# A change to a kernel

A Trainium2 kernel in raw Bass. Each change is traced through the code before it is run; then its result is given, and at the end why.

## The inputs

From the reference program:

~~~python
kernel_name = 'mk_xattn_ffn_d1_seqx_r4_23e59d'
~~~

The reference program's inputs, by name, type and shape:

~~~text
x: float32 [8, 256, 256]
ctx_768: float32 [8, 256, 192]
L0_xattn_Wq: float32 [256, 256]
L0_xattn_Wk: float32 [256, 192]
L0_xattn_Wv: float32 [256, 192]
L0_xattn_Wo: float32 [256, 256]
L0_xattn_bo: float32 [256]
L0_ffn_gw: float32 [256, 32]
L0_ffn_gb: float32 [32]
L0_ffn_w1: float32 [32, 256, 128]
L0_ffn_b1: float32 [32, 128]
L0_ffn_w3: float32 [32, 256, 128]
L0_ffn_b3: float32 [32, 128]
L0_ffn_w2: float32 [32, 128, 256]
L0_ffn_b2: float32 [32, 256]
L0_ffn_sw1: float32 [256, 256]
L0_ffn_sb1: float32 [256]
L0_ffn_sw3: float32 [256, 256]
L0_ffn_sb3: float32 [256]
L0_ffn_sw2: float32 [256, 256]
L0_ffn_sb2: float32 [256]
~~~

## The kernel

This version passes the check below. Parts that the changes do not touch are left out, as marked.

~~~python
from contextlib import ExitStack
import concourse.bass as bass
from concourse import mybir
F32 = mybir.dt.float32
F32R = mybir.dt.float32r
BF16 = mybir.dt.bfloat16
I32 = mybir.dt.int32
U16 = mybir.dt.uint16
U32 = mybir.dt.uint32
ALU = mybir.AluOpType
ACT = mybir.ActivationFunctionType
X = mybir.AxisListType.X
P = 128
BATCHES, LQ, D = 8, 256, 256
DKV = 192
HEADS, HD = 4, 64
TOKENS = BATCHES * LQ
TPB = LQ // P
TILES = TOKENS // P
KD = D // P
KC = DKV // 2
EXPERTS, INTER, TOPK = 32, 128, 4
GROUPS, GSIZE, TOPG = 8, 4, 4
SHARED = 2 * INTER
KS = SHARED // P
EPS = 1e-5
REGION = P + TOKENS
DISPATCH_ROWS = EXPERTS * REGION
ROW = D + 2 * EXPERTS
UNROLL = 6
HALF_STEP = UNROLL // 2
SLOT_TILES = -(-((TOKENS * TOPK + EXPERTS * (P - 1)) // P) // UNROLL) * UNROLL
LAST = SLOT_TILES // UNROLL - 1
LEAST = -(-(TOKENS * TOPK // P) // UNROLL) - 2
OUT_ROWS = TOKENS
SHARES = TOPK * TOKENS
IDLE = HALF_STEP - 1
GROUPED = (4, 4, 4, 2, 1, 1)
HALVES = 2
HALF = TILES // HALVES
SIXTH = 10923
MARK = 9.0
ABSENT = -5.0
PAD = EXPERTS // 2
WHOLE = 3
STEP_COUNT = 25
BODIES = SLOT_TILES // UNROLL
WORD_MAX = 0x7FFF7FFF
RSQRT_MAGIC = 0x5F3759DF
class Steps:
    def __init__(self, eng, sem):
        self.eng, self.sem, self.base, self.n, self.at = eng, sem, 0, 0, {}
    def body(self, base):
        self.base, self.n, self.at = base, 0, {}
    def did(self, ins, name):
        ins.then_inc(self.sem, 1)
        self.n += 1
        self.at[name] = self.n
    def count(self, name):
        return self.base + self.at[name]
    def need(self, name):
        self.eng.wait_ge(self.sem, self.count(name))
    def need_apart(self, name, other):
        nth = self.count(name)
        if not isinstance(nth, int):
            nth = self.eng.snap(self.eng.to_reg(nth), min_val=1)
        self.eng.wait_ge(other, 1)
        self.eng.wait_ge(self.sem, nth)
def spread(ap, axis, n):
    ap = ap.unsqueeze(axis)
    shape = list(ap.shape)
    shape[axis] = n
    return ap.to_broadcast(shape)
def product3(pe, y, stationary, moving, start, stop):
    for n, (w, x) in enumerate(((0, 0), (0, 1), (1, 0))):
        ins = pe.matmul(y, stationary[w], moving[x], start=start and n == 0, stop=stop and n == 2)
    return ins
def run_slots(eng, steps, slot, begin=lambda i, final=0: None):
    more, whole = steps
    assert LEAST * UNROLL >= 8
    begin(0)
    for u in range(-2, UNROLL):
        slot(0, u)
    with eng.Fori(1, LAST) as i:
        with eng.If(i < more + LEAST):
            begin(i)
            for u in range(UNROLL):
                slot(i, u)
    begin(more, UNROLL)
    with eng.If(whole < more):
        for u in range(HALF_STEP + 3):
            slot(more, u, HALF_STEP)
    with eng.Else():
        for u in range(UNROLL + 3):
            slot(more, u, UNROLL)
def values(eng, regs, row, last):
    eng.load(regs, row)
    return [eng.snap(r, min_val=0, max_val=last) for r in regs]
def steps_of(eng, steps):
    return [eng.value_load(steps[0:1, n:n + 1], min_val=0, max_val=LAST - LEAST) for n in range(2)]
class TileExperts:
    def __init__(self, eng, words, name, ahead=False):
        self.eng, self.words, self.ahead = eng, words, ahead
        self.at = {n: eng.alloc_register(f"{name}{n + 1}") for n in range(-1, 1 + ahead)}
        self.held = {}
    def move(self, to, of):
        self.eng.reg_mov(self.at[to], self.at[of])
        self.held[to] = self.eng.snap(self.at[to], min_val=0, max_val=WORD_MAX)
    def load(self, to, row):
        self.held[to], = values(self.eng, [self.at[to]], self.words[0:1, bass.ds(row, 1)], WORD_MAX)
    def begin(self, i, final=0):
        row, first = i + LEAST if final else i, isinstance(i, int) and i == 0
# ... lines 113 to 120 left out
    def of(self, u, d):
        n = u + d
        return (self.held[n // UNROLL] >> (16 * (n % UNROLL // 3) + 5 * (n % 3))) & (EXPERTS - 1)
def lies(i, u, d, final):
    return not (isinstance(i, int) and i * UNROLL + u + d < 0) and not (final and u + d >= final)
def ring(i, u, d, final):
    past = LEAST if final else 0
    return i * UNROLL + (past * UNROLL + u + d), (u + d) % UNROLL, i + (past + (u + d) // UNROLL)
def build(nc, a, out):
    with ExitStack() as ctx:
        def sb(name, shape, dt=F32):
            return ctx.enter_context(nc.sbuf_tensor(name, shape, dt))
        places = {}
        def slab(name, size):
            room = sb(name, [P, size])
            places[name] = nc.sbuf_base - 4 * size
            return room
        def within(name, shape, place, first):
            return nc.alloc_sbuf_tensor_at(name, [P, *shape], F32R, offset=places[place] + 4 * first)
        def sem(name):
            return ctx.enter_context(nc.semaphore(name))
        dispatch = nc.dram_tensor("dispatch", [DISPATCH_ROWS + IDLE * P, ROW], F32, kind="Internal").ap()
        shares = nc.dram_tensor("shares", [SHARES + (EXPERTS + IDLE) * P, D], F32, kind="Internal").ap()
        W13 = KD * 2 * INTER
        EC = EXPERTS // BATCHES
        WALL = W13 + D
# ... lines 147 to 163 left out
        PARTS = (0, 32, 64)
        ident = sb("ident", [P, P])
# ... lines 166 to 172 left out
        earlier = sb("earlier", [P, P], BF16)
        ones = sb("ones", [P, P], BF16)
        iota_e = sb("iota_e", [P, EXPERTS])
        region0 = sb("region0", [P, EXPERTS])
# ... lines 177 to 215 left out
        E_X_CHUNKS = -(-UNROLL * ROW // (KD * LQ))
# ... lines 217 to 259 left out
        FILL = 4
        gsum2 = sb("gsum2", [P, TPB, GROUPS + FILL])
        gtop = sb("gtop", [P, TPB, FILL + 8])
        gkept = sb("gkept", [P, TPB, GROUPS + FILL])
        masked = sb("masked", [P, TPB, EXPERTS + FILL])
        top = sb("top", [P, TPB, FILL + 8])
        marked = sb("marked", [P, TPB, EXPERTS + FILL])
        picked = slab("picked", TPB * EXPERTS * 4)
        chosen = sb("chosen", [P, TPB, EXPERTS], BF16)
        base = sb("base", [P, EXPERTS])
        rowof = sb("rowof", [P, TPB, EXPERTS])
        rows_own = sb("rows_own", [P, TPB, EXPERTS])
        rowtop = sb("rowtop", [P, TPB, 8])
        chosenT = sb("chosenT", [EXPERTS, TPB, P], BF16)
        slot_now = sb("slot_now", [P, 2, TPB * TOPK], U32)
        cnt = nc.alloc_sbuf_tensor_at("cnt", [P, 3, PAD + EXPERTS], F32, offset=places["bo"])
        cnti = nc.alloc_sbuf_tensor_at("cnti", [P, EXPERTS], I32, offset=places["bo"] + 4 * 3 * (PAD + EXPERTS))
        cols = nc.alloc_sbuf_tensor_at("cols", [P, 4], F32, offset=places["bo"] + 4 * (3 * PAD + 4 * EXPERTS))
        table = nc.alloc_sbuf_tensor_at("table", [1, 2, P], I32, offset=places["picked"])
        packed = nc.alloc_sbuf_tensor_at("packed", [1, 2 * BODIES + 2], U16, offset=places["picked"])
        begun = nc.alloc_sbuf_tensor_at("begun", [1, 2 * (LAST - LEAST)], F32, offset=places["bo"] + 4 * (3 * PAD + 4 * EXPERTS) + 32)
        begun_sums = sb("begun_sums", [1, 2])
        steps = sb("steps", [1, 2], I32)
        share_tiles = nc.alloc_sbuf_tensor_at("share_tiles", [1, TOPK - 1, UNROLL], F32, offset=places["bo"] + 4 * (3 * PAD + 4 * EXPERTS) + 96)
        sixths = nc.alloc_sbuf_tensor_at("sixths", [1, TOPK - 1, UNROLL], I32, offset=places["bo"] + 4 * (3 * PAD + 4 * EXPERTS) + 192)
        share_landed = nc.alloc_sbuf_tensor_at("share_landed", [1, (TOPK - 1) * UNROLL], I32, offset=places["picked"] + 256)
        packing = sb("packing", [P, 2 * BODIES + 2])
        e_number = nc.alloc_sbuf_tensor_at("e_number", [P, UNROLL], U32, offset=places["work"] + 4 * (2048 + 8))
        psS = ctx.enter_context(nc.psum_tensor("psS", [P, 4, 512], F32))
        psF = ctx.enter_context(nc.psum_tensor("psF", [P, 3, 512], F32))
        psG = ctx.enter_context(nc.psum_tensor("psG", [P, 512], F32))
        names = """x0_in x1_in x2_in xr_in wk_in wv_in wq_in wo_in gate_in bias_in shared_in w_in
            consts v_steps p_steps padding_ready
            norm1 xn_ready xnT_psum xnT_ready q_psum k_psum v_psum q_ready k_ready v_ready
            scores_psum nmax_ready probs_ready prcp_ready wide_ready turned_psum turned_ready pT_psum pT_ready attT_psum
            attT_ready proj_psum bias_split x1_ready xn2_ready xn2T_psum xn2T_ready xn2T_kept
            gate_psum gate_max gate_exp chosen_ready chosenT_psum chosenT_ready rank_psum rank_taken slots_ready
            cw_kept steps_ready table_cols table_psum table_ready padding_in
            sh_psum sh_silu sh_ready cw_copied cwT_psum cwT_ready sh_out_psum sh_added
            wkv_rounded wkv_split ctx_rounded ctx_split
            weights_rounded weights_split chunk_rounded chunk_split hs_split
            ew_ready exT_psum exT_ready eh_psum eg_ready em_ready ey_psum
            meta_copied shares_landed y_summed out_done""".split()
        s = {n: sem(n) for n in names}
        scattered = sem("scattered")
        ctx_in = [sem(f"ctx_in{i}") for i in range(2)]
        stats_ready = [sem(f"stats_ready{j}") for j in range(TPB)]
        rows_in = [sem(f"rows_in{r}") for r in range(UNROLL)]
        ey_ready = [sem(f"ey_ready{r}") for r in range(UNROLL)]
        added = [sem(f"added{r}") for r in range(UNROLL)]
        plane_in = [[sem(f"plane_in{k}_{h}") for h in range(HALVES)] for k in range(TOPK - 1)]
        shares_in = [sem(f"shares_in{g}") for g in range(len(GROUPED))]
        CONSTS = 14
        def wait_apart(eng, semaphore, value):
            eng.wait_ge(s["consts"], 1)
            eng.wait_ge(semaphore, value)
        def shared_bank(c, m):
            if c == 0:
                return psS[:, 0, :] if m else psF[:, 0, :]
            return psS[:, 2 * (c % 2) + m, :]
        def hidden_bank(u):
            return psF[:, 0, 0:2 * P] if u % 3 == 2 else psS[:, 2 + u % 3, 0:2 * P]
        def y_bank(u):
            return psG[:, 0:D] if u % 3 == 0 else psF[:, u % 3, 0:D]
        def proj_bank(b, j):
            last = isinstance(b, int) and b == BATCHES - 1
            return psF[:, 1 if j else 2 if last else 0, 0:D]
        def shares_bank(b):
            last = isinstance(b, int) and b == BATCHES - 1
            return psF[:, 2 if last else 0, :]
        block = ctx.enter_context(nc.Block())
        ds = bass.ds
        MID = (2, BATCHES - 2)
        @block.sync
        def _(sp):
            xv = a["x"].rearrange("(t p) d -> p t d", p=P)
            def context(b, par):
                sp.dma_start(ctx_now[0:KC, par], a["ctxT"][:, :, ds(b * LQ, LQ)]).then_inc(ctx_in[par], 16)
            sp.dma_start(x[:, 0:TPB, :], xv[:, 0:TPB, :]).then_inc(s["x0_in"], 16)
            sp.dma_start(wq, a["wq"]).then_inc(s["wq_in"], 16)
            sp.dma_start(x[:, TPB:2 * TPB, :], xv[:, TPB:2 * TPB, :]).then_inc(s["x1_in"], 16)
            context(1, 1)
            sp.wait_ge(s["wv_in"], 16)
            sp.dma_start(x[:, 2 * TPB:3 * TPB, :], xv[:, 2 * TPB:3 * TPB, :]).then_inc(s["x2_in"], 16)
            sp.dma_start(x[:, 3 * TPB:, :], xv[:, 3 * TPB:, :]).then_inc(s["xr_in"], 16)
            sp.dma_start(bo[:, :], a["bo"].partition_broadcast(P)).then_inc(s["bias_in"], 16)
# ... lines 346 to 353 left out
            def expert_weights(b):
                sp.dma_start(w[:, ds(b * EC, EC), :], a["w"][:, ds(b * EC, EC), :]).then_inc(s["w_in"], 16)
            fronts = dispatch[0:DISPATCH_ROWS].rearrange("(e r) d -> r e d", e=EXPERTS)[0:P]
            def expert_padding(b):
                sp.dma_start(fronts[:, ds(b * EC, EC), :], spread(padding[:, :], 1, EC)).then_inc(s["padding_in"], 16)
            sp.wait_ge(s["padding_ready"], 3)
            idle = dispatch[DISPATCH_ROWS:, :].rearrange("(i p) d -> p i d", p=P)
            sp.dma_start(idle[:, :, 0:D + EXPERTS], spread(padding[:, 0:D + EXPERTS], 1, IDLE)).then_inc(s["padding_in"], 16)
            sp.dma_start(idle[:, :, D + EXPERTS:ROW], idle_index[:, :, :]).then_inc(s["padding_in"], 16)
            expert_padding(0)
            expert_padding(1)
# ... lines 365 to 372 left out
            LATER = EXPERTS - 2
            sp.dma_start(w[:, EXPERTS - 2 * EC:LATER, :], a["w"][:, EXPERTS - 2 * EC:LATER, :]).then_inc(s["w_in"], 16)
            row_regs = [sp.alloc_register(f"row{r}") for r in range(UNROLL)]
            def load(i, past=0, first=0, last=UNROLL - 1):
                rows = values(sp, row_regs[first:last + 1], table[0:1, 1, ds(i * UNROLL + (past * UNROLL + first), last + 1 - first)], DISPATCH_ROWS + (IDLE - 1) * P)
                for r in range(first, last + 1):
                    if not isinstance(i, int):
                        sp.wait_ge(s["meta_copied"], i * UNROLL + (past * UNROLL + r - UNROLL + 1))
                    sp.dma_start(e_x[:, r, :], dispatch[ds(rows[r - first], P), :]).then_inc(rows_in[r], 16)
            sp.wait_ge(s["sh_added"], WHOLE)
            sp.wait_ge(s["weights_split"], 2)
            sp.dma_start(w[:, LATER:, :], a["w"][:, LATER:, :]).then_inc(s["w_in"], 16)
            sp.wait_ge(s["padding_in"], 16 * (BATCHES + 2))
            sp.wait_ge(scattered, 16 * TPB * TOPK * BATCHES)
            sp.wait_ge(s["chunk_split"], E_X_CHUNKS - WHOLE)
            sp.wait_ge(s["table_ready"], 1)
            load(0)
            sp.wait_ge(s["steps_ready"], 1)
            more, whole = steps_of(sp, steps)
            with sp.Fori(1, LAST) as i:
# ... lines 393 to 398 left out
            ov = out.rearrange("(t p) d -> p t d", p=P)
            sp.wait_ge(s["steps_ready"], 2)
            for k in range(TOPK - 1):
                counts = [sp.value_load(share_landed[0:1, n:n + 1], min_val=1, max_val=16 * BODIES) for n in range(k * UNROLL, (k + 1) * UNROLL)]
# ... lines 403 to 408 left out
            for g, n in enumerate(GROUPED):
                sp.dma_start(y_all[:, TOPK - 1, t:t + n, :], sv[TOPK - 1][:, t:t + n, :]).then_inc(shares_in[g], 16)
                t += n
            t = 0
# ... lines 413 to 418 left out
        def _(pool):
# ... lines 420 to 445 left out
            def count(dst, pattern, base, step):
                return pool.iota(dst, pattern=pattern, base=base, channel_multiplier=step, allow_small_or_imprecise_dtypes=True)
            count(iota_e[:, :], [[1, EXPERTS]], 0, 0).then_inc(s["consts"], 1)
            count(region0[:, :], [[REGION, EXPERTS]], P, 0).then_inc(s["consts"], 1)
            count(iota_p[:, :], [[0, 1]], 0, 1).then_inc(s["consts"], 1)
            st.did(count(token[:, 0:1], [[0, 1]], 0, TILES), "token")
# ... lines 452 to 458 left out
            def rest(low, whole, high, done):
                pool.tensor_tensor(low, whole, high.bitcast(F32), ALU.subtract).then_inc(s[done], 1)
            pool.wait_ge(s["wkv_rounded"], 1)
            rest(wk_low[0:KC], wk[0:KC], wk_high[0:KC], "wkv_split")
# ... lines 463 to 485 left out
            def split_chunk(c):
                pool.wait_ge(s["chunk_rounded"], c - WHOLE + 1)
                rest(xn2_low[c % 3][:, :, :], xn2T_all[:, c], xn2_high[c % 3][:, :, :], "chunk_split")
            def scatter(b, par, paced):
                wait_apart(pool, s["slots_ready"], b + 1)
                if b >= 1:
                    pool.wait_ge(scattered, 16 * TPB * TOPK * b)
                for n in range(TPB * TOPK):
                    if n in paced:
                        event, nth = paced[n]
                        wait_apart(pool, s[event], nth)
                    pool.indirect_dma_start(
                        dispatch, bass.IndirectOffsetOnAxis(ap=slot_now[:, par, n:n + 1], axis=0), xn2[:, par, n // TOPK, :], None).then_inc(scattered, 16)
                pool.tensor_copy(cw[:, TPB * b:TPB * b + TPB, 0:EXPERTS], xn2[:, par, :, D:D + EXPERTS]).then_inc(s["cw_kept"], 1)
            def in_step(b):
                if b == BATCHES - 1:
# ... lines 502 to 528 left out
            def nth_of(i, past=0):
                n = i + (past + 1)
                return n if isinstance(i, int) else pool.snap(pool.to_reg(n), min_val=1)
            def combine(u, nth, i=None, past=0):
                if i is not None:
                    ahead = i * UNROLL + (past * UNROLL + u + 2)
                    wait_apart(pool, s["ey_psum"], ahead if isinstance(i, int) else pool.snap(pool.to_reg(ahead), min_val=1))
                wait_apart(pool, ey_ready[u], nth)
                pool.indirect_dma_start(shares, bass.IndirectOffsetOnAxis(ap=e_number[:, u:u + 1], axis=0), e_y[:, u, :],
                                        None).then_inc(added[u], 16)
            def all_added(tiles):
                for r in range(UNROLL):
                    pool.wait_ge(added[r], more * 16 + 16 * (LEAST + (1 if r < tiles else 0)))
            for u in range(UNROLL):
                combine(u, nth_of(0), 0)
            pool.wait_ge(s["steps_ready"], 1)
            more, whole = steps_of(pool, steps)
            with pool.Fori(1, LAST) as i:
# ... lines 547 to 563 left out
        def _(act):
# ... lines 565 to 571 left out
            def norm_out(b):
                act.wait_ge(s["xnT_psum"], b + 1)
                act.activation(xnT, psF[:, 2, :].rearrange("p (k n) -> p k n", k=KD), ACT.Copy).then_inc(s["xnT_ready"], 1)
            def q_out(b):
                act.wait_ge(s["q_psum"], b + 1)
                act.activation(qT, psF[:, 2, :].rearrange("p (k n) -> p k n", k=KD), ACT.Copy,
                               scale=float(HD) ** -0.5).then_inc(s["q_ready"], 1)
            def k_out(b):
                act.wait_ge(s["k_psum"], b + 1)
                act.activation(kT, psF[:, 1, :].rearrange("p (k n) -> p k n", k=KD), ACT.Copy).then_inc(s["k_ready"], 1)
            def v_out(b, par):
                act.wait_ge(s["v_psum"], b + 1)
                act.activation(v_sb[:, par], psF[:, 0, :].rearrange("p (k n) -> p k n", k=2), ACT.Copy).then_inc(s["v_ready"], 1)
            def exps(b, j):
                act.wait_ge(s["nmax_ready"], TPB * b + (j + 1))
                for hp in range(HEADS):
                    ins = act.activation(probs[:, j, hp, :], psS[:, 2 * j + hp // 2, (hp % 2) * LQ:(hp % 2 + 1) * LQ], ACT.Exp,
                                         bias=nmax[:, j, hp:hp + 1], accum_out=psums[:, j, hp:hp + 1])
                ins.then_inc(s["probs_ready"], 1)
            def gate_exps(b):
                act.wait_ge(s["gate_max"], b + 1)
                for j in range(TPB):
                    ins = act.activation(gexp[:, j, :], logit[:, j, :], ACT.Exp, bias=gmax[:, j:j + 1], accum_out=gsum[:, j:j + 1])
                ins.then_inc(s["gate_exp"], 1)
            def probs_out(b, j):
                act.wait_ge(s["pT_psum"], TPB * b + (j + 1))
                act.activation(pT[:, j], psS[:, 2 * j:2 * j + 2, :].rearrange("p t (h q) -> p t h q", h=HEADS), ACT.Copy).then_inc(s["pT_ready"], 1)
            def turned_out(b):
                act.wait_ge(s["turned_psum"], b + 1)
                act.activation(turned, shares_bank(b).rearrange("p (k q) -> p k q", k=KD), ACT.Copy).then_inc(s["turned_ready"], 1)
            def round_context(b, par, nth):
                act.wait_ge(ctx_in[par], 16 * nth)
                act.activation(ctx_high[0:KC, par], ctx_now[0:KC, par], ACT.Copy).then_inc(s["ctx_rounded"], 1)
# ... lines 605 to 647 left out
            def chosen_out(b):
                act.wait_ge(s["chosenT_psum"], b + 1)
                if not isinstance(b, int) or b >= 1:
                    act.wait_ge(s["rank_psum"], b)
                with nc.allow_low_precision("zeros and ones"):
                    act.activation(chosenT[:, :, :], psF[0:EXPERTS, 2, 0:LQ].rearrange("p (t q) -> p t q", t=TPB), ACT.Copy).then_inc(s["chosenT_ready"], 1)
            def norm2_out(b):
                act.wait_ge(s["xn2T_psum"], b + 1)
                act.activation(xn2T, psG[:, :].rearrange("p (k n) -> p k n", k=KD), ACT.Copy).then_inc(s["xn2T_ready"], 1)
            def norm2_keep(b):
                act.wait_ge(s["xn2T_ready"], b + 1)
                act.activation(xn2T_all[:, ds(b, 1), :, :].rearrange("p a k n -> p (a k) n"), xn2T, ACT.Copy).then_inc(s["xn2T_kept"], 1)
            def round_chunk(c):
                act.wait_ge(s["xn2T_kept"], c + 1)
# ... lines 662 to 665 left out
            def weights_now(c):
                act.wait_ge(s["cw_kept"], c + 1)
                if c >= 1:
                    act.wait_ge(s["cwT_psum"], c)
                act.activation(cw_now[:, :, :], cw[:, TPB * c:TPB * c + TPB, :], ACT.Copy).then_inc(s["cw_copied"], 1)
            def weights_out(c):
                act.wait_ge(s["cwT_psum"], c + 1)
                if c >= 1:
                    act.wait_ge(s["sh_out_psum"], c)
                act.activation(cwT[:, :, :], psF[0:EXPERTS + 1, 2, 0:LQ].rearrange("p (t q) -> p t q", t=TPB), ACT.Copy).then_inc(s["cwT_ready"], 1)
            def silu(c, m):
                act.wait_ge(s["sh_psum"], KS * c + (m + 1))
                act.activation(hs[:, c % 2, m, :], shared_bank(c, m)[:, 0:LQ], ACT.Silu, bias=sb13[:, m:m + 1]).then_inc(s["sh_silu"], 1)
# ... lines 679 to 700 left out
            for c in range(BATCHES):
# ... lines 702 to 721 left out
                if c == 5:
                    act.wait_ge(s["table_psum"], 1)
                    act.activation(table[0:1, 1, :], psG[0:1, 0:P], ACT.Copy).then_inc(s["table_ready"], 1)
                    act.activation(packed[0:1, :], psG[0:1, P:P + 2 * BODIES + 2], ACT.Copy).then_inc(s["table_ready"], 1)
            tile_experts = TileExperts(act, packed[0:1, :].bitcast(I32), "act_word")
            def experts(i, u, final=0):
                if lies(i, u, 2, final):
                    t, _, _ = ring(i, u, 2, final)
                    act.wait_ge(s["exT_psum"], t + 1)
                    act.activation(e_xT[:, (u + 2) % 3], psS[:, u % 2, 0:D].rearrange("p (k q) -> p k q", k=KD), ACT.Copy).then_inc(s["exT_ready"], 1)
                if lies(i, u, -1, final):
                    t, r, n = ring(i, u, -1, final)
                    if not isinstance(n, int) or n >= 1:
                        act.wait_ge(added[r], n * 16)
                    own = ds(tile_experts.of(u, -1), 1)
                    act.activation(e_meta[:, r:r + 1], e_weight[:, r, own], ACT.Copy)
                    act.activation(e_number[:, r:r + 1], e_index[:, r, own], ACT.Copy).then_inc(s["meta_copied"], 1)
                if lies(i, u, 0, final):
                    t, _, _ = ring(i, u, 0, final)
                    act.wait_ge(s["eh_psum"], t + 1)
                    act.activation(e_g[:, u % 3, :], hidden_bank(u)[:, 0:P], ACT.Silu,
                                   bias=b13[:, 0, ds(tile_experts.of(u, 0), 1)]).then_inc(s["eg_ready"], 1)
            act.wait_ge(s["table_ready"], 2)
            act.wait_ge(s["w_in"], 16 * (BATCHES + 1))
            act.wait_ge(s["steps_ready"], 1)
            run_slots(act, steps_of(act, steps), experts, tile_experts.begin)
        @block.tensor
        def _(pe):
# ... lines 750 to 762 left out
            def context(b, par):
                return (ctx_high[0:KC, par], ctx_low[0:KC, par]), not (isinstance(b, int) and b == 0)
# ... lines 765 to 862 left out
            def ranks(b):
                pe.wait_ge(s["chosen_ready"], b + 1)
                pe.wait_ge(s["q_ready"], min(b + 4, BATCHES) if isinstance(b, int) else b + 4)
                pe.matmul(psG[:, 0:32], earlier[:, :], chosen[:, 0, :], start=True, stop=True)
                pe.matmul(psG[:, 32:64], earlier[:, :], chosen[:, 1, :], start=True, stop=False)
# ... lines 868 to 873 left out
            def rank_index(b):
                index = psG[:, 128:128 + TPB * EXPERTS]
                pe.matmul(index, same[:, :], token_parts[:, 0:1].to_broadcast([P, TPB * EXPERTS]), start=True, stop=False)
                pe.matmul(index, same[:, :], spread(token_parts[:, ds(TPB * b + 1, TPB)], 2, EXPERTS), start=False, stop=False)
                pe.wait_ge(s["chosenT_ready"], b + 1)
                for j in range(TPB):
                    ins = pe.matmul(index[:, j * EXPERTS:(j + 1) * EXPERTS], chosenT[:, j, :], planes_of[:, :], start=False, stop=j == TPB - 1)
                ins.then_inc(s["rank_psum"], 1)
# ... lines 882 to 982 left out
            step(BATCHES - 1, 1, False, False, True, True)
            last = BATCHES - 1
            for c in range(BATCHES):
                shared_down(c, c % 2)
                if c == 3:
                    ranks(last)
                if c == 1:
                    norm2_T(last, 1)
                    pe.wait_ge(s["weights_split"], 2)
                if c + 2 < BATCHES:
                    shared_up(c + 2, 0)
                    if c == 1:
                        gate(last)
                    shared_up(c + 2, 1)
                if c == 0:
                    ranks(last - 1)
                    rank_index(last - 1)
                if c == 3:
                    rank_index(last)
                if c == 5:
                    pe.wait_ge(s["table_cols"], 2)
                    pe.matmul(psG[0:1, P:P + 2 * BODIES + 2], cols[:, 0:1], packing[:, :], start=True, stop=True)
                    pe.matmul(psG[0:1, 0:P], cols[:, 1:2], ident[:, :], start=True, stop=True).then_inc(s["table_psum"], 1)
            tile_experts = TileExperts(pe, packed[0:1, :].bitcast(I32), "pe_word")
            def experts(i, u, final=0):
                if lies(i, u, 0, final):
                    pe.wait_ge(s["exT_ready"], ring(i, u, 0, final)[0] + 1)
                if lies(i, u, 2, final):
                    t, r, n = ring(i, u, 2, final)
                    pe.wait_ge(rows_in[r], 16 * (n + 1))
                    for k in range(KD):
                        ins = pe.transpose(psS[:, u % 2, k * P:(k + 1) * P], e_x[:, r, k * P:(k + 1) * P], ident[:, :])
                    ins.then_inc(s["exT_psum"], 1)
                if lies(i, u, 0, final):
                    t, _, _ = ring(i, u, 0, final)
                    pe.wait_ge(s["ew_ready"], t + 1)
                    if isinstance(i, int) and i == 0 and u == 2:
                        pe.wait_ge(s["sh_added"], BATCHES)
                    if lies(i, u, -3, final):
                        pe.wait_ge(s["em_ready"], t - 2)
                    for m in range(2):
                        for k in range(KD):
                            ins = pe.matmul(hidden_bank(u)[:, m * P:(m + 1) * P], e_w13k[:, u % UNROLL, k, m * INTER:(m + 1) * INTER],
                                            e_xT[:, u % 3, k, :], start=(k == 0), stop=(k == KD - 1))
                    ins.then_inc(s["eh_psum"], 1)
                if lies(i, u, -2, final):
                    t, _, _ = ring(i, u, -2, final)
                    pe.wait_ge(s["em_ready"], t + 1)
                    if lies(i, u, -5, final):
                        _, r, n = ring(i, u, -5, final)
                        pe.wait_ge(ey_ready[r], n + 1)
                    pe.matmul(y_bank(u + 1), e_mT[:, (u + 1) % 3, :],
                              w[:, ds(tile_experts.of(u, -2), 1), W13:].rearrange("p a n -> p (a n)"), start=True, stop=True).then_inc(s["ey_psum"], 1)
            pe.wait_ge(s["sh_ready"], KS * BATCHES)
            pe.wait_ge(s["table_ready"], 2)
            pe.wait_ge(s["w_in"], 16 * (BATCHES + 1))
            pe.wait_ge(s["steps_ready"], 1)
            run_slots(pe, steps_of(pe, steps), experts, tile_experts.begin)
        @block.vector
        def _(dve):
            st = Steps(dve, s["v_steps"])
            def rounded(high, whole):
                return dve.tensor_copy(high, whole)
            def round_context(b, par, nth):
                dve.wait_ge(ctx_in[par], 16 * nth)
                rounded(ctx_high[0:KC, par], ctx_now[0:KC, par]).then_inc(s["ctx_rounded"], 1)
            def rest_of_context(b, par):
                dve.wait_ge(s["ctx_rounded"], b)
                dve.tensor_tensor(ctx_low[0:KC, par], ctx_now[0:KC, par], ctx_high[0:KC, par].bitcast(F32), ALU.subtract).then_inc(s["ctx_split"], 1)
            def rsqrt_var(n, var):
                st.did(dve.tensor_scalar(rsq[:, 0, 0:n], var, EPS, None, ALU.add), "var")
            def rsqrt_half(n):
                st.need("var")
                st.did(dve.tensor_scalar(rsq[:, 1, 0:n].bitcast(I32), rsq[:, 0, 0:n].bitcast(I32), 1, None, ALU.arith_shift_right), "half")
            def rsqrt_guess(n):
                st.need("half")
                y = rsq[:, 1, 0:n].bitcast(I32)
                st.did(dve.tensor_scalar(y, y, -1.0, float(RSQRT_MAGIC), ALU.mult, ALU.add), "root")
            def newton_wy(n, tmp):
                st.need("root")
                st.did(dve.tensor_tensor(tmp, rsq[:, 0, 0:n], rsq[:, 1, 0:n], ALU.mult), "wy")
            def newton_wyy(n, tmp):
                st.need("wy")
                st.did(dve.scalar_tensor_tensor(tmp, tmp, -0.5, rsq[:, 1, 0:n], ALU.mult, ALU.mult), "wyy")
            def newton_root(n, tmp, to=None):
                st.need("wyy")
                y = rsq[:, 1, 0:n]
                st.did(dve.scalar_tensor_tensor(y if to is None else to, tmp, 1.5, y, ALU.add, ALU.mult), "root")
            def maxima(b, j):
                dve.wait_ge(s["scores_psum"], TPB * b + (j + 1))
                dve.tensor_reduce(nmax[:, j, :], psS[:, 2 * j:2 * j + 2, :].rearrange("p a (c n) -> p a c n", c=2), X, ALU.max,
                                  negate=True).then_inc(s["nmax_ready"], 1)
            def share(b):
                dve.wait_ge(s["probs_ready"], TPB * (b + 1))
                dve.reciprocal(prcp[:, :, :], psums[:, :, :]).then_inc(s["prcp_ready"], 1)
            def divide(b):
                dve.wait_ge(s["turned_ready"], b + 1)
                dve.wait_ge(s["attT_psum"], b + 1)
                dve.tensor_tensor(attT, psF[:, 1, :].rearrange("p (k q) -> p k q", k=KD), turned,
                                  ALU.mult).then_inc(s["attT_ready"], 1)
            for loaded, t0, t1 in (("x0_in", 0, TPB), ("x1_in", TPB, 2 * TPB), ("x2_in", 2 * TPB, 3 * TPB), ("xr_in", 3 * TPB, TILES)):
                dve.wait_ge(s[loaded], 16)
# ... lines 1085 to 1100 left out
                st.need("root")
                dve.scalar_tensor_tensor(nmr1[:, t0:t1], mv1[:, t0:t1, 0], -1.0, rstd1[:, t0:t1], ALU.mult, ALU.mult).then_inc(s["norm1"], 1)
                if loaded == "x1_in":
                    for given, high, whole in (("wk_in", wk_high, wk), ("wv_in", wv_high, wv)):
# ... lines 1105 to 1110 left out
            dve.wait_ge(s["gate_in"], 32)
            dve.tensor_copy(base[:, :], region0[:, :]).then_inc(s["rank_taken"], 1)
            def by_group(z):
                return z[:, :, :].rearrange("p t (g c) -> p (t g) c", c=GSIZE)
            def gate_logits(b):
                dve.wait_ge(s["gate_psum"], b + 1)
                st.did(dve.tensor_tensor(logit[:, :, :], psG[:, 0:TPB * EXPERTS].rearrange("p (t e) -> p t e", t=TPB),
                                         spread(gb[:, :], 1, TPB), ALU.add), "logit")
            def gate_maxima():
                st.need("logit")
                dve.tensor_reduce(gmax[:, :], logit[:, :, :], X, ALU.max, negate=True).then_inc(s["gate_max"], 1)
            def route_pairs(b):
                dve.wait_ge(s["gate_exp"], b + 1)
# ... lines 1124 to 1128 left out
            def route_groups():
                st.need("pairs")
                st.did(dve.tensor_reduce(gsum2[:, :, 0:GROUPS], pairs[:, :, :].rearrange("p (t g) c -> p t g c", t=TPB), X, ALU.max), "groups")
            def route_top_groups():
                st.need_apart("groups", s["consts"])
                for j in range(TPB):
                    ins = dve.max(gtop[:, j, FILL:], gsum2[:, j, :])
                st.did(ins, "group order")
            def route_keep():
                st.need_apart("group order", s["consts"])
                for j in range(TPB):
                    ins = dve.match_replace(gkept[:, j, :], gtop[:, j, 0:8], gsum2[:, j, :], MARK)
                st.did(ins, "groups kept")
# ... lines 1142 to 1147 left out
            def route_best():
                st.need_apart("masked", s["consts"])
                for j in range(TPB):
                    ins = dve.max(top[:, j, FILL:], masked[:, j, :])
                st.did(ins, "best")
            def route_mark():
                st.need_apart("best", s["consts"])
                for j in range(TPB):
                    ins = dve.match_replace(marked[:, j, :], top[:, j, 0:8], masked[:, j, :], MARK)
                st.did(ins, "marked")
            def route_chosen():
                st.need("marked")
                with nc.allow_low_precision("zeros and ones"):
                    ins = dve.tensor_scalar(chosen[:, :, :], marked[:, :, 0:EXPERTS], MARK, None, ALU.is_ge)
                ins.then_inc(s["chosen_ready"], 1)
            def route_weights(b, par):
                dve.wait_ge(s["chosen_ready"], b + 1)
                for j in range(TPB):
                    dve.scalar_tensor_tensor(xn2[:, par, j, D:D + EXPERTS], masked[:, j, 0:EXPERTS], grcp[:, j:j + 1], chosen[:, j, :], ALU.mult, ALU.mult)
            def rank_rows(b):
                dve.wait_ge(s["rank_psum"], b + 1)
                dve.wait_ge(s["rank_taken"], b + 1)
                st.did(dve.tensor_tensor(rowof[:, :, :], psG[:, 0:TPB * EXPERTS].rearrange("p (t e) -> p t e", t=TPB),
                                         spread(base[:, :], 1, TPB), ALU.add), "rowof")
            def rank_base(par):
                st.need("rowof")
                st.did(dve.tensor_tensor(rows_own[:, :, :], rowof[:, :, :], chosen[:, :, :], ALU.mult), "rows own")
                st.did(dve.tensor_tensor(base[:, :], psG[:, 64:64 + EXPERTS], base[:, :], ALU.add), "base")
                dve.tensor_copy(xn2[:, par, :, D + EXPERTS:ROW],
                                psG[:, 128:128 + TPB * EXPERTS].rearrange("p (t e) -> p t e", t=TPB)).then_inc(s["rank_taken"], 1)
            def rank_top():
                st.need_apart("rows own", s["consts"])
                for j in range(TPB):
                    ins = dve.max(rowtop[:, j, :], rows_own[:, j, :])
                st.did(ins, "row order")
            def rank_out(par):
                st.need("row order")
                dve.tensor_copy(slot_now[:, par, :].rearrange("p (t k) -> p t k", t=TPB), rowtop[:, :, 0:TOPK]).then_inc(s["slots_ready"], 1)
            def rows_of(b, j):
                return x[:, ds(TPB * b + j, 1), :].rearrange("p a d -> p (a d)")
            def residual(b, j):
                dve.wait_ge(s["proj_psum"], TPB * b + (j + 1))
                dve.tensor_tensor(rows_of(b, j), proj_bank(b, j), rows_of(b, j), ALU.add).then_inc(s["x1_ready"], 1)
            def norm2(b, par, tail, attended=True):
                n, tmp = TPB, rstd2[:, :]
                nth = b + 1 if isinstance(b, int) else dve.snap(dve.to_reg(b + 1), min_val=1)
                for j in range(TPB):
                    residual(b, j)
                    wait_apart(dve, s["x1_ready"], TPB * b + (j + 1))
                    dve.bn_stats(st2[:, j, :], rows_of(b, j)).then_inc(stats_ready[j], 1)
                if tail:
# ... lines 1199 to 1214 left out
                if attended:
                    share(b + 1)
                rsqrt_half(n)
                rsqrt_guess(n)
# ... lines 1219 to 1222 left out
                if not attended:
                    shared_hidden(1)
                if tail:
                    rank_rows(b - 1)
                newton_wy(n, tmp)
                if tail:
                    rank_base(1 - par)
                newton_wyy(n, tmp)
                if tail:
                    rank_top()
                newton_root(n, tmp, rstd2[:, :])
                if tail:
                    rank_out(1 - par)
                st.need("root")
                if not isinstance(b, int) or b >= 2:
                    dve.wait_ge(scattered, 16 * TPB * TOPK * (b - 1))
                    dve.wait_ge(s["cw_kept"], b - 1)
                for j in range(TPB):
                    dve.tensor_scalar(xn2[:, par, j, 0:D], rows_of(b, j), mv2[:, j, 0:1], rstd2[:, j:j + 1], ALU.subtract,
                                      ALU.mult).then_inc(s["xn2_ready"], 1)
            def shared_hidden(c):
                for m in range(KS):
                    dve.wait_ge(s["sh_silu"], KS * c + (m + 1))
                    dve.scalar_tensor_tensor(hs[:, c % 2, m, :], shared_bank(c, m)[:, LQ:2 * LQ], sb13[:, KS + m:KS + m + 1], hs[:, c % 2, m, :],
                                             ALU.add, ALU.mult).then_inc(s["sh_ready"], 1)
            def split_hidden(c):
                dve.wait_ge(s["sh_ready"], KS * (c + 1))
                st.did(rounded(hs_high[c % 2][:, :, :], hs[:, c % 2]), "high")
                st.need("high")
                dve.tensor_tensor(hs_low[c % 2][:, :, :], hs[:, c % 2], hs_high[c % 2][:, :, :].bitcast(F32), ALU.subtract).then_inc(s["hs_split"], 1)
            def shared_add(c):
                dve.wait_ge(s["sh_out_psum"], c + 1)
                xt = x[:, TPB * c:TPB * c + TPB, :]
                dve.tensor_tensor(xt, psF[:, c % 2, :].rearrange("p (t d) -> p t d", t=TPB), xt, ALU.add).then_inc(s["sh_added"], 1)
            def step(b, par, front, front2, tail, tail2):
                if tail:
# ... lines 1259 to 1285 left out
            last = BATCHES - 1
            norm2(last, 1, True, attended=False)
            shared_add(0)
            shared_hidden(2)
            shared_add(1)
            gate_logits(last)
            gate_maxima()
            route_pairs(last)
            route_groups()
            shared_hidden(3)
            split_hidden(3)
            route_top_groups()
            route_keep()
            route_mask()
            route_best()
            route_mark()
            route_chosen()
            route_weights(last, 1)
            shared_add(2)
            shared_hidden(4)
            split_hidden(4)
            rank_rows(last)
            rank_base(1)
            rank_top()
            rank_out(1)
            shared_add(3)
            shared_hidden(5)
            split_hidden(5)
            dve.wait_ge(s["rank_taken"], BATCHES + 1)
            st.did(dve.memset(cnt[:, :, :], 0.0), "cnt0")
            st.did(dve.scalar_tensor_tensor(cnti[:, :], base[:, :], float(P - 1), region0[:, :], ALU.add, ALU.subtract), "tokens")
            st.need("tokens")
            st.did(dve.tensor_scalar(cnti[:, :], cnti[:, :], P.bit_length() - 1, None, ALU.arith_shift_right), "tiles")
            st.need("tiles")
            st.need("cnt0")
            st.did(dve.tensor_copy(cnt[:, 0, PAD:], cnti[:, :]), "prefix0")
            k, cur, n = 1, 0, 0
            while k < EXPERTS:
                st.need(f"prefix{n}")
                n += 1
                st.did(dve.tensor_tensor(cnt[:, 1 - cur, PAD:], cnt[:, cur, PAD:], cnt[:, cur, PAD - k:PAD + EXPERTS - k], ALU.add), f"prefix{n}")
                k, cur = 2 * k, 1 - cur
            ends, other, expert, idle_row = cnt[:, cur, PAD:], cnt[:, 1 - cur, PAD:], cols[:, 2:3], cols[:, 3:4]
            tile0 = cnt[:, 2, PAD:]
            st.need(f"prefix{n}")
            st.did(dve.tensor_scalar(begun[:, :], iota_e[0:1, 2 * (LEAST + 1):2 * (LAST + 1)], float(HALF_STEP), ends[0:1, EXPERTS - 1:EXPERTS], ALU.mult, ALU.is_lt), "begun")
            st.did(dve.tensor_scalar(other, ends, iota_p[:, 0:1], None, ALU.is_le), "before")
            st.need("begun")
            st.did(dve.tensor_reduce(begun_sums[:, :], begun[:, :].rearrange("p (i h) -> p h i", h=2), X, ALU.add), "begun sums")
            st.did(dve.scalar_tensor_tensor(tile0, ends, -float(P), base[:, :], ALU.mult, ALU.add), "tile0")
            st.did(dve.tensor_scalar(idle_row, ends[:, EXPERTS - 1:EXPERTS], -float(P), float(DISPATCH_ROWS), ALU.mult, ALU.add), "idle row")
            st.need("before")
            st.did(dve.tensor_reduce(expert, other, X, ALU.add), "expert")
            st.did(dve.tensor_tensor(share_tiles[:, :, :], spread(ends[0:1, EXPERTS - TOPK:EXPERTS - 1], 2, UNROLL), spread(iota_e[0:1, 0:UNROLL], 1, TOPK - 1), ALU.subtract), "share tiles")
            st.need("begun sums")
            dve.tensor_copy(steps[:, :], begun_sums[:, :]).then_inc(s["steps_ready"], 1)
            st.need("share tiles")
            st.did(dve.tensor_scalar(sixths[:, :, :], share_tiles[:, :, :], float(UNROLL - 1), float(SIXTH), ALU.add, ALU.mult), "sixths")
            st.need("sixths")
            dve.tensor_scalar(share_landed[:, :].rearrange("p (k r) -> p k r", k=TOPK - 1), sixths[:, :, :], 16, 4, ALU.arith_shift_right, ALU.logical_shift_left).then_inc(s["steps_ready"], 1)
            st.need("expert")
            st.did(dve.tensor_scalar(other, iota_e[:, :], expert, None, ALU.is_equal), "own")
            st.need("idle row")
            st.did(dve.tensor_scalar(cnt[:, 1 - cur, PAD - 1:PAD], expert, EXPERTS - 0.5, idle_row, ALU.is_gt, ALU.mult), "idle")
            dve.tensor_scalar(cols[:, 0:1], expert, EXPERTS - 1.0, None, ALU.min).then_inc(s["table_cols"], 1)
            st.need("own")
            st.did(dve.tensor_tensor(other, other, tile0, ALU.mult), "tile0 of own")
            st.need("tile0 of own")
            st.need("idle")
            st.did(dve.tensor_reduce(cnt[:, 2, 0:1], cnt[:, 1 - cur, PAD - 1:], X, ALU.add), "begin")
            st.need("begin")
            dve.scalar_tensor_tensor(cols[:, 1:2], iota_p[:, 0:1], float(P), cnt[:, 2, 0:1], ALU.mult, ALU.add).then_inc(s["table_cols"], 1)
            for c in range(4, BATCHES - 2):
                shared_add(c)
                if c + 2 < BATCHES:
                    shared_hidden(c + 2)
                    split_hidden(c + 2)
            tile_experts = TileExperts(dve, packed[0:1, :].bitcast(I32), "dve_word", True)
            def experts(i, u, final=0):
                if isinstance(i, int) and i == 0 and u == 0:
                    shared_add(BATCHES - 2)
                    shared_add(BATCHES - 1)
                if lies(i, u, -1, final):
                    t, _, _ = ring(i, u, -1, final)
                    dve.wait_ge(s["eg_ready"], t + 1)
                    if lies(i, u, -4, final):
                        dve.wait_ge(s["ey_psum"], t - 2)
                    dve.scalar_tensor_tensor(e_mT[:, (u + 2) % 3, :], hidden_bank(u + 2)[:, P:2 * P], b13[:, 1, ds(tile_experts.of(u, -1), 1)],
                                             e_g[:, (u + 2) % 3, :], ALU.add, ALU.mult).then_inc(s["em_ready"], 1)
                if lies(i, u, 2, final):
                    dve.tensor_copy(e_w13[:, (u + 2) % UNROLL, :], w[:, ds(tile_experts.of(u, 2), 1), 0:W13].rearrange("p a n -> p (a n)")).then_inc(s["ew_ready"], 1)
                if lies(i, u, -3, final):
                    t, r, n = ring(i, u, -3, final)
                    dve.wait_ge(s["ey_psum"], t + 1)
                    dve.wait_ge(s["meta_copied"], t + 1)
                    dve.tensor_scalar(e_y[:, r, :], y_bank(u), e_meta[:, r:r + 1], None,
                                      ALU.mult).then_inc(ey_ready[r], 1)
            dve.wait_ge(s["table_ready"], 2)
            dve.wait_ge(s["w_in"], 16 * (BATCHES + 1))
            dve.wait_ge(s["steps_ready"], 1)
            run_slots(dve, steps_of(dve, steps), experts, tile_experts.begin)
            for k in range(TOPK - 1):
# ... lines 1388 to 1395 left out
            for g, n in enumerate(GROUPED):
                xt = x[:, t:t + n, :]
                dve.wait_ge(shares_in[g], 16)
                dve.tensor_tensor(xt, y_all[:, TOPK - 1, t:t + n, :], xt, ALU.add).then_inc(s["y_summed"], 1)
                t += n
_OUT = (BATCHES, LQ, D)
def _halves(w):
    return w.reshape(2, w.shape[0] // 2, -1).transpose(1, 0, 2)
def kernel(**inputs):
# ... lines 1405 to 1427 left out
    aps = {n: nc.dram_tensor(f"in_{n}", v.shape, mb.dt.from_np(v.dtype), kind="ExternalInput").ap() for n, v in laid.items()}
    out = nc.dram_tensor("out", [OUT_ROWS, D], F32, kind="ExternalOutput").ap()
# ... lines 1430 to 1433 left out
~~~

## The check

Each version is built for the chip and then run in the instruction-level simulator with its race detector on. The run must end, and the outputs must be finite and agree with the reference within bounds. A version can fail by a data race, a semaphore race, a deadlock, NaN or inf, wrong values, a read of memory that it has not written, or a refusal by the build. The simulator fills memory that was never written with NaN and refuses most reads of bytes that still belong to an earlier tile.

## Change 1, to the kernel above

~~~diff
--- before.py
+++ after.py
@@ -270,6 +270,12 @@
         rowof = sb("rowof", [P, TPB, EXPERTS])
         rows_own = sb("rows_own", [P, TPB, EXPERTS])
         rowtop = sb("rowtop", [P, TPB, 8])
+        EARLY = 2
+        lowest = sb("lowest", [P, BATCHES, TPB, EARLY])
+        latest = sb("latest", [P, EARLY])
+        latest_row = sb("latest_row", [1, EARLY])
+        ended = sb("ended", [1, EARLY, EXPERTS])
+        early_tiles = sb("early_tiles", [1, EARLY])
         chosenT = sb("chosenT", [EXPERTS, TPB, P], BF16)
         slot_now = sb("slot_now", [P, 2, TPB * TOPK], U32)
         cnt = nc.alloc_sbuf_tensor_at("cnt", [P, 3, PAD + EXPERTS], F32, offset=places["bo"])
@@ -294,7 +300,7 @@
             scores_psum nmax_ready probs_ready prcp_ready wide_ready turned_psum turned_ready pT_psum pT_ready attT_psum
             attT_ready proj_psum bias_split x1_ready xn2_ready xn2T_psum xn2T_ready xn2T_kept
             gate_psum gate_max gate_exp chosen_ready chosenT_psum chosenT_ready rank_psum rank_taken slots_ready
-            cw_kept steps_ready table_cols table_psum table_ready padding_in
+            cw_kept steps_ready table_cols table_psum latest_rows latest_psum table_ready padding_in
             sh_psum sh_silu sh_ready cw_copied cwT_psum cwT_ready sh_out_psum sh_added
             wkv_rounded wkv_split ctx_rounded ctx_split
             weights_rounded weights_split chunk_rounded chunk_split hs_split
@@ -330,6 +336,7 @@
         block = ctx.enter_context(nc.Block())
         ds = bass.ds
         MID = (2, BATCHES - 2)
+        LATEST0 = P + 2 * BODIES + 2
         @block.sync
         def _(sp):
             xv = a["x"].rearrange("(t p) d -> p t d", p=P)
@@ -1003,6 +1010,10 @@
                     pe.wait_ge(s["table_cols"], 2)
                     pe.matmul(psG[0:1, P:P + 2 * BODIES + 2], cols[:, 0:1], packing[:, :], start=True, stop=True)
                     pe.matmul(psG[0:1, 0:P], cols[:, 1:2], ident[:, :], start=True, stop=True).then_inc(s["table_psum"], 1)
+                    pe.wait_ge(s["latest_rows"], 1)
+                    for k in range(EARLY):
+                        ins = pe.matmul(psG[0:1, LATEST0 + k * P:LATEST0 + (k + 1) * P], latest[:, k:k + 1], ident[:, :], start=True, stop=True)
+                    ins.then_inc(s["latest_psum"], 1)
             tile_experts = TileExperts(pe, packed[0:1, :].bitcast(I32), "pe_word")
             def experts(i, u, final=0):
                 if lies(i, u, 0, final):
@@ -1036,7 +1047,7 @@
             pe.wait_ge(s["sh_ready"], KS * BATCHES)
             pe.wait_ge(s["table_ready"], 2)
             pe.wait_ge(s["w_in"], 16 * (BATCHES + 1))
-            pe.wait_ge(s["steps_ready"], 1)
+            pe.wait_ge(s["steps_ready"], 2)
             run_slots(pe, steps_of(pe, steps), experts, tile_experts.begin)
         @block.vector
         def _(dve):
@@ -1180,9 +1191,13 @@
                 for j in range(TPB):
                     ins = dve.max(rowtop[:, j, :], rows_own[:, j, :])
                 st.did(ins, "row order")
-            def rank_out(par):
+            def rank_out(b, par):
                 st.need("row order")
                 dve.tensor_copy(slot_now[:, par, :].rearrange("p (t k) -> p t k", t=TPB), rowtop[:, :, 0:TOPK]).then_inc(s["slots_ready"], 1)
+                own = lowest[:, ds(b, 1), :, :].rearrange("p a t k -> p (a t) k")
+                ins = dve.tensor_copy(own, rowtop[:, :, TOPK - EARLY:TOPK])
+                if isinstance(b, int) and b == BATCHES - 1:
+                    st.did(ins, "lowest")
             def rows_of(b, j):
                 return x[:, ds(TPB * b + j, 1), :].rearrange("p a d -> p (a d)")
             def residual(b, j):
@@ -1232,7 +1247,7 @@
                     rank_top()
                 newton_root(n, tmp, rstd2[:, :])
                 if tail:
-                    rank_out(1 - par)
+                    rank_out(b - 1, 1 - par)
                 st.need("root")
                 if not isinstance(b, int) or b >= 2:
                     dve.wait_ge(scattered, 16 * TPB * TOPK * (b - 1))
@@ -1307,11 +1322,13 @@
             rank_rows(last)
             rank_base(1)
             rank_top()
-            rank_out(1)
+            rank_out(last, 1)
             shared_add(3)
             shared_hidden(5)
             split_hidden(5)
             dve.wait_ge(s["rank_taken"], BATCHES + 1)
+            st.need("lowest")
+            dve.tensor_reduce(latest[:, :], lowest[:, :, :, :].rearrange("p b t k -> p k (b t)"), X, ALU.max).then_inc(s["latest_rows"], 1)
             st.did(dve.memset(cnt[:, :, :], 0.0), "cnt0")
             st.did(dve.scalar_tensor_tensor(cnti[:, :], base[:, :], float(P - 1), region0[:, :], ALU.add, ALU.subtract), "tokens")
             st.need("tokens")
@@ -1336,13 +1353,8 @@
             st.did(dve.tensor_scalar(idle_row, ends[:, EXPERTS - 1:EXPERTS], -float(P), float(DISPATCH_ROWS), ALU.mult, ALU.add), "idle row")
             st.need("before")
             st.did(dve.tensor_reduce(expert, other, X, ALU.add), "expert")
-            st.did(dve.tensor_tensor(share_tiles[:, :, :], spread(ends[0:1, EXPERTS - TOPK:EXPERTS - 1], 2, UNROLL), spread(iota_e[0:1, 0:UNROLL], 1, TOPK - 1), ALU.subtract), "share tiles")
             st.need("begun sums")
             dve.tensor_copy(steps[:, :], begun_sums[:, :]).then_inc(s["steps_ready"], 1)
-            st.need("share tiles")
-            st.did(dve.tensor_scalar(sixths[:, :, :], share_tiles[:, :, :], float(UNROLL - 1), float(SIXTH), ALU.add, ALU.mult), "sixths")
-            st.need("sixths")
-            dve.tensor_scalar(share_landed[:, :].rearrange("p (k r) -> p k r", k=TOPK - 1), sixths[:, :, :], 16, 4, ALU.arith_shift_right, ALU.logical_shift_left).then_inc(s["steps_ready"], 1)
             st.need("expert")
             st.did(dve.tensor_scalar(other, iota_e[:, :], expert, None, ALU.is_equal), "own")
             st.need("idle row")
@@ -1360,6 +1372,25 @@
                 if c + 2 < BATCHES:
                     shared_hidden(c + 2)
                     split_hidden(c + 2)
+            dve.wait_ge(s["table_ready"], 2)
+            dve.wait_ge(s["latest_psum"], 1)
+            st.did(dve.tensor_reduce(latest_row[:, :], psG[0:1, LATEST0:LATEST0 + EARLY * P].rearrange("p (k t) -> p k t", k=EARLY), X, ALU.max), "latest row")
+            st.need("latest row")
+            for k in range(EARLY):
+                own = EARLY - 1 - k
+                ins = dve.scalar_tensor_tensor(ended[0:1, k, :], region0[0:1, :], latest_row[0:1, own:own + 1], ends[0:1, :], ALU.is_le, ALU.mult)
+            st.did(ins, "ended")
+            st.need("ended")
+            st.did(dve.tensor_reduce(early_tiles[:, :], ended[:, :, :], X, ALU.max), "early tiles")
+            st.need("early tiles")
+            dve.tensor_tensor(share_tiles[0:1, EARLY:, :], spread(ends[0:1, EXPERTS - TOPK + EARLY:EXPERTS - 1], 2, UNROLL),
+                              spread(iota_e[0:1, 0:UNROLL], 1, TOPK - 1 - EARLY), ALU.subtract)
+            st.did(dve.tensor_tensor(share_tiles[0:1, 0:EARLY, :], spread(early_tiles[0:1, :], 2, UNROLL), spread(iota_e[0:1, 0:UNROLL], 1, EARLY),
+                                     ALU.subtract), "share tiles")
+            st.need("share tiles")
+            st.did(dve.tensor_scalar(sixths[:, :, :], share_tiles[:, :, :], float(UNROLL - 1), float(SIXTH), ALU.add, ALU.mult), "sixths")
+            st.need("sixths")
+            dve.tensor_scalar(share_landed[:, :].rearrange("p (k r) -> p k r", k=TOPK - 1), sixths[:, :, :], 16, 4, ALU.arith_shift_right, ALU.logical_shift_left).then_inc(s["steps_ready"], 1)
             tile_experts = TileExperts(dve, packed[0:1, :].bitcast(I32), "dve_word", True)
             def experts(i, u, final=0):
                 if isinstance(i, int) and i == 0 and u == 0:
~~~

### Trace

1. The hunks, in order.
- H1: new SBUF tensors `lowest` [128,8,2,2], `latest` [128,2], `latest_row` [1,2], `ended` [1,2,32], `early_tiles` [1,2].
- H2: new semaphores `latest_rows`, `latest_psum`.
- H3: constant `LATEST0`.
- H4: at c == 5 PE waits for `latest_rows`, runs two matmuls into `psG[0:1, ...]` and increments `latest_psum`.
- H5: PE's wait on `steps_ready` goes from 1 to 2.
- H6 to H8: `rank_out(b, par)` also copies `rowtop[:, :, 2:4]` into `lowest[:, b]`, with a step "lowest" on `v_steps` for b = 7.
- H9: DVE reduces `lowest` into `latest` and increments `latest_rows`.
- H10: the `share_tiles`, `sixths`, `share_landed` block leaves the table section, and the second `steps_ready` increment with it.
- H11: that block returns after the `shared_add` loop, with planes 0 and 1 from `early_tiles`, reading `psG`.

2. Shapes. SLOT_TILES: (8192 + 32·127)//128 = 95, rounded up to 96, so BODIES = 16 and LATEST0 = 128 + 34 = 162. The matmuls write columns 162..290 and 290..418 of 512, clear of the table at 0..162. Each is [128,1] against `ident` [128,128], fp32, like the neighbouring `cols[:, 1:2]` matmul. `start=True` clears bits and not data, as the Trainium skill's "PSUM — Partial Sum Buffer" states, so the table columns survive. The new tensors hold about 410 bytes a partition; the total cannot be formed.

3. Is `lowest` whole before H9 reads it? `norm2(b)` with `tail` writes index b−1, and `rank_out(last, 1)` writes 7. The callers other than `norm2(last, ...)` are in `step`, which is left out; `slots_ready` is awaited at b+1 for every scatter, so each batch has one `rank_out`. `st.need("lowest")` waits on the last copy only. Earlier copies precede it on the same FIFO queue, and index 6 is followed by awaited DVE steps such as "logit". No unwritten read shows.

4. Does the "lowest" step disturb STEP_COUNT = 25? It fires only for integer b = 7. `norm2(last, ...)` passes 6, so only the call after the loop counts, and it comes after the last body. The loop arithmetic stays intact.

5. Can the next `rank_top` overwrite `rowtop` under the new copy? The copy follows `st.need("row order")`, so its read is ordered after the writer. For b < 7 it carries no increment. The next `dve.max(rowtop...)` sits behind `need_apart("rows own")` of the next batch, a wait on a later instruction of the same FIFO engine, with a whole routing pass between. That wait closes it.

6. PE's new writes into the bank `psG`. The order on PE at c == 5 is: wait `table_cols` ≥ 2, matmul of `packing`, matmul of the table with `.then_inc(s["table_psum"], 1)`, wait `latest_rows` ≥ 1, then matmuls k = 0 and k = 1. On DVE the `latest_rows` increment is issued before the `cnt` memset, and both `table_cols` increments come about twenty awaited steps later. So `latest_rows` is already 1 when PE passes `table_cols` ≥ 2, and the new wait holds nothing back.

7. Who else touches `psG` at that moment? ACT at c == 5 does `act.wait_ge(s["table_psum"], 1)` and then reads `psG[0:1, 0:P]` and `psG[0:1, P:P + 2 * BODIES + 2]`, each incrementing `table_ready`. `psG` is [P, 512] fp32, one bank, and all these accesses lie on partition 0, quadrant 0. `table_psum` fires when the table matmul completes, which is before the two new matmuls. PE's wait `table_ready` ≥ 2 stands only after the loop over c. ACT's reads do not wait for `latest_psum`; no ACT hunk exists. Between the table matmul and the new ones PE has only the `latest_rows` wait. ACT's two reads and PE's two writes are therefore unordered in both directions. The bytes are disjoint (0..162 against 162..418), but the Trainium skill's "PSUM — Partial Sum Buffer" states that a TensorE write and a ScalarE read on one bank and quadrant collide even on disjoint columns. The ACT lines before this block (702 to 721) are left out; they predate the change, and the printed wait on `table_psum` is what releases the reads. A PE signal issued after the new matmuls would have to come from c = 6 or later (`sh_out_psum` 7, the `cwT_psum` of c = 6), and the printed lines show no such wait. This is a bank conflict that the old code lacked, since there the signalling matmul was the last write to the bank.

8. DVE's read of `psG` in H11 follows `table_ready` ≥ 2 and `latest_psum` ≥ 1, so it is ordered after ACT's reads and PE's writes. The later write `y_bank(0)` = `psG[:, 0:D]` by PE is now behind `steps_ready` ≥ 2, raised after "latest row" through the step chain. Earlier DVE reads of `psG` in `rank_base(1)` precede `table_cols`. These three are sound.

9. Is there a cycle? DVE in H11 needs PE at c == 5 and ACT's table copies; PE's block there waits for `table_cols` and `latest_rows`, raised earlier, and the copies for `table_psum`. PE at `steps_ready` ≥ 2 has already issued c = 6 and 7. `shared_down` is left out, but DVE's `shared_add(6)` and `(7)` already lay behind `table_ready` ≥ 2 and `steps_ready` in the passing order, and H11 sits just before those waits and needs nothing from them. The two `steps_ready` increments remain in DVE order, `steps` first. No deadlock shows.

10. Aliases. `share_landed` lies at `picked` + 256, 72 bytes. `packed` covers bytes 0..68, and `table[0:1, 1, :]` starts at 512. `ends` in `cnt` covers 576 bytes of `bo`, `cnti` runs to 704, `share_tiles` starts at 800 and `sixths` at 896. Nothing between rewrites `ends`. The unsignalled write of `share_tiles[0:1, 2:]` is followed on DVE by the signalled write of planes 0 and 1, which "sixths" awaits; FIFO order makes that wait cover it.

11. Values. `rowtop` is descending, so column 3 is the lowest chosen row and column 2 the next. With k = 0, `own` = 1 gives column 3. `region0[e]` = 128 + e·2176 ≤ latest row holds for experts up to the largest lowest-expert, and the maximum of the masked `ends` is that expert's end. Plane 2 keeps `ends[30:31]`, as the old `ends[28:31]` gave. Rows stay below 69,632, exact in fp32. Whether plane 0 belongs to the lowest expert rests on `planes_of`, left out; the old bounds 28, 29, 30 agree with that reading. The DVE adds of planes 0 to 2 and SP's reads of these planes are also left out.

12. Weighing. The new matmuls write bank `psG`, quadrant 0, with nothing ordering them against ACT's table copies, and that lack of order holds on every schedule the printed lines allow. It arises at c == 5, before H11 and the expert loop. The other places close or rest on omitted lines. The forecast is a data race in the form of a PSUM bank conflict.

Verdict before the run: it fails with a data race (chance of passing: 22 in 100).

### Result

The version failed with a data race.

~~~text
PsumBankConflict: PSUM bank conflict (core 0): Activation READ(psG) and the earlier PE WRITE(psG) both use PSUM bank 7, partitions 0-31, and nothing orders them: the earlier instruction is PE instruction #948 and engine Activation is only synchronized with PE instructions through #946.
Prior Instruction I-3419 :  PE Matmult out=[dt.float32@psG_set+290:[[512, 1], [1, 128]]] in=[dt.float32@ident_set:[[128, 128], [1, 128]], dt.float32@latest_set+1:[[2, 128], [1, 1]]] start_tensor_calc=True stop_tensor_calc=True tile_size=(128, 32) tile_position=(0, 0)  update:S[latest_psum]++1
Current Instruction I-1699 : ACT Activation wait:S[table_psum]>=1 out=[dt.int32@table_68_set+128:[[256, 1], [1, 128]]] in=[dt.float32@psG_set:[[512, 1], [1, 128]], 0, 1, 0] func=ActivationFunctionType.Copy  update:S[table_ready]++1
~~~

## Trying a fix

Step 7 found it: PE #948 (I-3419) is the k = 1 matmul at `psG` column 290, and I-1699 is ACT's table read, synchronized only through #946. Both new matmuls must precede the `table_psum` increment; moving them before the table matmuls needs no new wait.

~~~diff
--- before.py
+++ after.py
@@ -1009,10 +1009,10 @@
                 if c == 5:
                     pe.wait_ge(s["table_cols"], 2)
-                    pe.matmul(psG[0:1, P:P + 2 * BODIES + 2], cols[:, 0:1], packing[:, :], start=True, stop=True)
-                    pe.matmul(psG[0:1, 0:P], cols[:, 1:2], ident[:, :], start=True, stop=True).then_inc(s["table_psum"], 1)
                     pe.wait_ge(s["latest_rows"], 1)
                     for k in range(EARLY):
                         ins = pe.matmul(psG[0:1, LATEST0 + k * P:LATEST0 + (k + 1) * P], latest[:, k:k + 1], ident[:, :], start=True, stop=True)
                     ins.then_inc(s["latest_psum"], 1)
+                    pe.matmul(psG[0:1, P:P + 2 * BODIES + 2], cols[:, 0:1], packing[:, :], start=True, stop=True)
+                    pe.matmul(psG[0:1, 0:P], cols[:, 1:2], ident[:, :], start=True, stop=True).then_inc(s["table_psum"], 1)
             tile_experts = TileExperts(pe, packed[0:1, :].bitcast(I32), "pe_word")
             def experts(i, u, final=0):
~~~

The signalling table matmul is again the last `psG` write at c == 5, so `table_psum` orders ACT's reads after all four matmuls. DVE raises `latest_rows` before `table_cols`, so no cycle arises. The columns are disjoint and nothing accumulates, so the new order of clears is harmless. What remains is a fault hidden until now, in DVE's late block, in the earlier waits for planes 0 and 1, or in left-out lines. Passing is likely. Chance of passing: 85 in 100.

The patched version passed the check.

The pass confirms that `table_psum`, raised after all four matmuls, orders ACT's copies behind them; the patched version was not run on a chip. The patch cures the fault and keeps the whole change. The table matmuls, and so ACT's copies, now come after the `latest` matmuls. A wait on `table_ready` ≥ 2 before the added matmuls, or one by ACT on `latest_psum`, are other places to mend; neither was tried.

## Why change 1 failed

The rule that decides the case is in the message and in the Trainium skill, "PSUM — Partial Sum Buffer": accesses of two engines to one bank and quadrant must be ordered, whatever the columns. Before the change the matmul that raises `table_psum` was PE's last write to the bank ahead of ACT's copies, which protected them.

A chip would be harmed where the accesses overlap: a `PSUM_COLLISION` error and mostly wrong reads, here of the table (not run).

The trace in hindsight. Step 7 decided the case, and steps 2 and 6 supplied the columns and the fact that the `latest_rows` wait is already met. Step 10 has one slip that changes nothing: the 576 bytes are those of the whole `cnt` (3 × 48 × 4), of which `ends` is 128 bytes.

Step 7 left a doubt over the ACT lines before the copies; the message settles it, since it bounds what ACT has awaited of PE. Steps 3, 9 and 11 rested on left-out lines (`step`, `shared_down`, the definition of `planes_of`). The patched version keeps those lines and passes, so the simulator accepts them for these inputs; the chip is not run.

To carry over. When matmuls are added into free columns of a PSUM bank that another engine reads or writes, check for each access of that engine to the same quadrant that it is ordered after the last added matmul, for instance by a wait for a semaphore raised by that matmul or a later one, or that the added matmuls are ordered after that access. Disjoint columns give no protection.
